# A change to a kernel

A Trainium2 kernel in Tile for eight cores. Each change is traced through the code before it is run; then its result is given, and at the end why.

## The inputs

From the reference program:

~~~python
kernel_name = 'mk_xattn_ffn_d1_seqx_r4_8b3185'
~~~

The reference program's inputs, by name, type and shape, before any split over the cores:

~~~text
x: bfloat16 [4, 512, 512]
ctx_512: bfloat16 [4, 512, 128]
L0_xattn_q_norm_w: bfloat16 [512]
L0_xattn_k_norm_w: bfloat16 [128]
L0_xattn_w_out: bfloat16 [512, 512]
L0_ffn_w_router: bfloat16 [512, 128]
L0_ffn_w_gate: bfloat16 [512, 2048]
L0_ffn_w_up: bfloat16 [512, 2048]
L0_ffn_w_down: bfloat16 [256, 512]
L0_ffn_amplitudes: bfloat16 [128, 8, 2]
L0_ffn_expert_scale: bfloat16 [128]
L0_ffn_shared_w_gate: bfloat16 [512, 512]
L0_ffn_shared_w_up: bfloat16 [512, 512]
L0_ffn_shared_w_down: bfloat16 [512, 512]
~~~

## The kernel

This version passes the check below.

~~~python
from contextlib import ExitStack
import ml_dtypes
import numpy as np
import concourse.bass as bass
from concourse import mybir
from concourse.libnrt import PhysicalAddress, logical_to_physical_core_id
from concourse.replica_groups import get_dma_mask_from_physical
BF = mybir.dt.bfloat16
F32 = mybir.dt.float32
ALU = mybir.AluOpType
ACT = mybir.ActivationFunctionType
P = 128
GROUP = [list(range(8))]
E = mybir.EngineType
BOUND2 = 75.0**2
ARRIVAL = (0, 2, 1, 3)
def input_shard_spec():
    return {
        "x": (("core_a", "core_b"), None, None),
        "ctx_512": (("core_a", "core_b"), None, None),
    }
def _tables():
    inv = 1.0 / 10000.0 ** (np.arange(0, 32, 2, dtype=np.float32) / 32.0)
    f = np.outer(np.arange(512, dtype=np.float32), inv)
    cos = np.concatenate([np.cos(f), np.cos(f)], -1)
    sin = np.concatenate([-np.sin(f), np.sin(f)], -1)
    q = np.zeros((2, P, 321), np.float32)
    i = np.arange(64)
    for h in range(2):
        for j in range(2):
            t = 2 * (128 * j + np.arange(P)) + h
            q[h, :, j * 64 : j * 64 + 32] = cos[t]
            q[h, :, j * 64 + 32 : j * 64 + 64] = sin[t]
        q[h, :, 256] = 2 * np.arange(P) + h
        q[h, :, 257:321] = 2 * i[None, :] + h >= np.arange(P)[:, None]
        q[h, :, 128:192] = np.where(2 * i[None, :] + h >= np.arange(P)[:, None], 0.0, -1e30)
    k = np.zeros((P, 256 + 128), np.float32)
    for kt in range(4):
        t = 128 * kt + np.arange(P)
        k[:, kt * 64 : kt * 64 + 32] = cos[t]
        k[:, kt * 64 + 32 : kt * 64 + 64] = sin[t]
    k[:, 256:] = np.eye(P)
    return q.astype(ml_dtypes.bfloat16), k.astype(ml_dtypes.bfloat16)
def kernel(tc, ins, outs):
    nc = tc.nc
    V, S, G, T, SP = nc.vector, nc.scalar, nc.gpsimd, nc.tensor, nc.sync
    out = outs[0]
    qt_np, kt_np = _tables()
    qtab = nc.inline_tensor(qt_np, name="qtab")
    ktab = nc.inline_tensor(kt_np, name="ktab")
    itab = nc.inline_tensor(np.tile(np.arange(256, dtype=np.float32), (P, 1)).astype(ml_dtypes.bfloat16), name="itab")
    pid = SP.partition_id()
    par = pid & 1
    with (
        tc.tile_pool(name="const", bufs=1) as cst,
        tc.tile_pool(name="w", bufs=1) as wp,
        tc.tile_pool(name="work", bufs=2) as wk,
        tc.tile_pool(name="ps", bufs=2, space=bass.MemoryType.PSUM) as pp,
    ):
        ctx = cst.tile([P, 4, P], BF, name="ctx")
        S.dma_start(out=ctx[:], in_=ins["ctx_512"][0].rearrange("(k p) c -> p k c", p=P))
        wkn = cst.tile([P, P], BF, name="wkn")
        S.dma_start(out=wkn[:], in_=ins["L0_xattn_k_norm_w"][:].unsqueeze(0).to_broadcast([P, P]))
        kc = cst.tile([P, 384], BF, name="kc")
        S.dma_start(out=kc[:], in_=ktab[:, :])
        wq = cst.tile([P, 512], BF, name="wq")
        S.dma_start(out=wq[:], in_=ins["L0_xattn_q_norm_w"][:].unsqueeze(0).to_broadcast([P, 512]))
        x = cst.tile([P, 2, 512], BF, name="x")
        xv = ins["x"][0].rearrange("(j p two) c -> two p j c", two=2, p=P)
        for j in range(2):
            SP.dma_start(out=x[:, j], in_=xv[bass.ds(par, 1)].squeeze(0)[:, j])
        qc = cst.tile([P, 321], BF, name="qc")
        SP.dma_start(out=qc[:], in_=qtab[bass.ds(par, 1)].squeeze(0))
        wr = wp.tile([P, 4, P], BF, name="wr")
        SP.dma_start(out=wr[:], in_=ins["L0_ffn_w_router"].rearrange("(a p) c -> p a c", p=P))
        wo = wp.tile([P, 4, 512], BF, name="wo")
        SP.dma_start(out=wo[:], in_=ins["L0_xattn_w_out"].rearrange("(a p) c -> p a c", p=P))
        amp = cst.tile([P, 16], BF, name="amp")
        G.dma_start(out=amp[:], in_=ins["L0_ffn_amplitudes"].rearrange("e k t -> e (k t)"))
        esc = cst.tile([P, 1], BF, name="esc")
        G.dma_start(out=esc[:], in_=ins["L0_ffn_expert_scale"][:].unsqueeze(1))
        def wload(name, lo, hi, tname):
            t = wp.tile([P, 4, hi - lo], BF, name=tname)
            SP.dma_start(out=t[:], in_=ins[name].rearrange("(a p) c -> p a c", p=P)[:, :, lo:hi])
            return t
        sg = wload("L0_ffn_shared_w_gate", 0, 512, "sg")
        su = wload("L0_ffn_shared_w_up", 0, 512, "su")
        wg, wu = [], []
        for f in range(4):
            wg.append(wload("L0_ffn_w_gate", f * 512, f * 512 + 512, f"wg{f}"))
            wu.append(wload("L0_ffn_w_up", f * 512, f * 512 + 512, f"wu{f}"))
        sd = wp.tile([P, 4, 512], BF, name="sd")
        SP.dma_start(out=sd[:], in_=ins["L0_ffn_shared_w_down"].rearrange("(a p) c -> p a c", p=P))
        wd = wp.tile([P, 2, 512], BF, name="wd")
        SP.dma_start(out=wd[:], in_=ins["L0_ffn_w_down"].rearrange("(a p) c -> p a c", p=P))
        iot = cst.tile([P, 256], BF, name="iot")
        SP.dma_start(out=iot[:], in_=itab[:, :])
        ident = kc[:, 256:384]
        nhalf = cst.tile([P, 4], F32, name="nhalf")
        V.memset(nhalf[:], -0.5)
        va = cst.tile([P, 4, 4, 33], BF, name="va")
        V.memset(va[:, :, :, 32:33], 1.0)
        warm = cst.tile([P, 512], BF, name="warm")
        V.memset(warm[:], 0.0)
        ph = [cst.tile([P, 2, 4, P], BF, name=f"ph{i}") for i in range(2)]
        phv = [t[:].rearrange("p a n q -> p (a n) q") for t in ph]
        for t in phv:
            V.memset(t[:, :, 0:64], 0.0)
        kss = cst.tile([P, 4], F32, name="kss")
        junk = wk.tile([P, 512], BF, name="junk")
        rk = cst.tile([P, 4], F32, name="rk")
        kw = wk.tile([P, 4, 4, 32], BF, name="kw")
        kr = cst.tile([P, 4, P], BF, name="kr")
        kT = cst.tile([P, 512], BF, name="kT")
        kcos = kc[:, 0:256].rearrange("p (k s d) -> p k s d", k=4, s=2)
        kn2 = cst.tile([P, 4], F32, name="kn2")
        junk2 = wk.tile([P, 512], BF, name="junk2")
        def rope(src, dst, cos, sin, tag, eng=V):
            a, b = src.shape[1], src.shape[2]
            t1 = wk.tile([P, a, b, 32], BF, name=f"r1{tag}")
            t2 = wk.tile([P, a, b, 32], BF, name=f"r2{tag}")
            V.tensor_tensor(t1[:], src[:], cos.unsqueeze(2).to_broadcast([P, a, b, 32]), ALU.mult)
            yield
            eng.tensor_tensor(t2[:, :, :, 0:16], src[:, :, :, 16:32], sin[:, :, 0:16].unsqueeze(2).to_broadcast([P, a, b, 16]), ALU.mult)
            eng.tensor_tensor(t2[:, :, :, 16:32], src[:, :, :, 0:16], sin[:, :, 16:32].unsqueeze(2).to_broadcast([P, a, b, 16]), ALU.mult)
            yield
            if a == 1:
                t1v, t2v = (t[:].rearrange("p a (g n) d -> p (a g) n d", g=4) for t in (t1, t2))
            else:
                t1v, t2v = t1[:], t2[:]
            eng.tensor_tensor(dst, t1v, t2v, ALU.add)
        def key_rope():
            V.tensor_tensor(kw[:].rearrange("p a b c -> p a (b c)"), ctx[:], wkn[:].unsqueeze(1).to_broadcast([P, 4, P]), ALU.mult)
            for kt in range(4):
                S.activation(junk[:, kt * P : kt * P + P], ctx[:, kt, :], ACT.Square, scale=P**-0.5, accum_out=kss[:, kt : kt + 1])
            ropes = rope(kw, kr[:].rearrange("p a (b c) -> p a b c", b=4), kcos[:, :, 0, :], kcos[:, :, 1, :], "k", G)
            next(ropes)
            next(ropes)
            for kt in range(4):
                S.activation(junk2[:, 0:P], kw[:, kt].rearrange("p b c -> p (b c)"), ACT.Square, accum_out=kn2[:, kt : kt + 1])
            yield
            for _ in ropes:
                pass
            kps = pp.tile([P, 512], BF, name="kps", tag="f", bufs=4)
            for kt in range(4):
                T.transpose(kps[:, kt * P : kt * P + P], kr[:, kt, :], ident)
            S.copy(kT[:], kps[:])
            yield
        def key_scale():
            V.tensor_scalar(kss[:], kss[:], 1e-5, 32.0, ALU.add, ALU.mult)
            G.tensor_tensor(rk[:], kss[:], nhalf[:], ALU.pow)
        rqs = cst.tile([P, 2], F32, name="rqs")
        qn2 = cst.tile([P, 2], F32, name="qn2")
        qsq = cst.tile([P, 2, 512], BF, name="qsq")
        junk3 = wk.tile([P, 512], BF, name="junk3")
        qws = []
        qT = [cst.tile([P, 4, P], BF, name=f"qT{j}") for j in range(2)]
        def query(j):
            st = wk.tile([P, 6], F32, name="st")
            mv = wk.tile([P, 2], F32, name="mv")
            V.bn_stats(st[:], x[:, j, :])
            V.bn_aggr(mv[:], st[:])
            rq = rqs[:, j : j + 1]
            vv = wk.tile([P, 1], F32, name="vv")
            V.tensor_scalar(vv[:], mv[:, 1:2], 1.0 + 1e-5, 1e-10, ALU.mult, ALU.add)
            G.tensor_tensor(rq, vv[:], nhalf[:, 0:1], ALU.pow)
            yield
            qw = wk.tile([P, 1, 16, 32], BF, name="qw")
            qws.append(qw)
            V.scalar_tensor_tensor(qw[:].rearrange("p a b c -> p (a b c)"), x[:, j, :], mv[:, 0:1], wq[:], ALU.subtract, ALU.mult)
            yield
            qr = wk.tile([P, 4, 4, 32], BF, name="qr")
            qtb = qc[:, j * 64 : j * 64 + 64].rearrange("p (a s d) -> p a s d", a=1, s=2)
            ropes = rope(qw, qr[:].rearrange("p n g d -> p g n d"), qtb[:, :, 0, :], qtb[:, :, 1, :], "q")
            next(ropes)
            next(ropes)
            dg = wk.tile([P, P], BF, name="dg")
            V.tensor_scalar(dg[:], ident, rq, None, ALU.mult)
            for _ in ropes:
                pass
            yield
            qps = pp.tile([P, 512], F32, name="qps", tag="f", bufs=4)
            for n in range(4):
                T.matmul(qps[:, n * P : n * P + P], lhsT=qr[:, n].rearrange("p g d -> p (g d)"), rhs=dg[:], start=True, stop=True)
            yield
            (S.copy if j == 0 else V.tensor_copy)(qT[j][:].rearrange("p a b -> p (a b)"), qps[:])
            yield
        def query_square(j):
            qw = qws[j][:].rearrange("p a b c -> p (a b c)")
            G.tensor_tensor(qsq[:, j, :], qw, qw, ALU.mult)
        def query_norm(j):
            V.tensor_scalar(junk3[:], qsq[:, j, :], rqs[:, j : j + 1], 0.0, ALU.mult, ALU.add, accum_out=qn2[:, j : j + 1])
        mask = qc[:, 128:256]
        def fill(n):
            wps = pp.tile([P, 512], F32, name="wps", tag="f", bufs=4)
            for _ in range(n):
                T.matmul(wps[:], lhsT=warm[:, 0:P], rhs=warm[:], start=True, stop=True)
        def causal():
            sp = sps.tile([P, 2, 512], F32, name="sp", tag="s")
            for gi in range(2):
                T.matmul(sp[:, gi, :], lhsT=ident, rhs=mask.unsqueeze(1).to_broadcast([P, 4, P]), start=True, stop=False)
            return sp
        def products(j, kt, gp, sp=None):
            first = sp is None
            if first:
                sp = sps.tile([P, 2, 512], F32, name="sp", tag="s")
            for gi in range(2):
                r = slice(64 * gp + 32 * gi, 64 * gp + 32 * gi + 32)
                T.matmul(sp[:, gi, :], lhsT=kT[r, kt * P : kt * P + P], rhs=qT[j][r, :, :], start=first, stop=True)
            return sp
        def half_products(j, gp, preset):
            kt = 2 * j + 1
            sp = sps.tile([P, 2, 512], F32, name="sp", tag="s")
            if preset:
                for gi in range(2):
                    T.matmul(sp[:, gi, 0:256], lhsT=ident, rhs=mask[:, 0:64].unsqueeze(1).to_broadcast([P, 4, 64]), start=True, stop=False)
            for gi in range(2):
                r = slice(64 * gp + 32 * gi, 64 * gp + 32 * gi + 32)
                T.matmul(sp[:, gi, 0:256], lhsT=kT[r, kt * P : kt * P + P], rhs=qT[j][r, :, 64:P], start=not preset, stop=True)
            return sp
        def exps(kt, sp):
            pt = wk.tile([P, 2, 4, P], BF, name="pt", bufs=6)
            S.activation(pt[:].rearrange("p a n q -> p (a n q)"), sp[:].rearrange("p a c -> p (a c)"), ACT.Exp, scale=rk[:, kt : kt + 1])
            return pt
        def half_exps(j, gp, sp):
            S.activation(
                ph[gp][:, :, :, 64:P],
                sp[:, :, 0:256].rearrange("p a (n q) -> p a n q", n=4),
                ACT.Exp,
                scale=rk[:, 2 * j + 1 : 2 * j + 2],
            )
        def hide(pv):
            V.tensor_tensor(pv, pv, qc[:, 257:321].unsqueeze(1).to_broadcast([P, pv.shape[1], 64]), ALU.mult)
        def av_tiles():
            return [pp.tile([P, 8, 33], F32, name="av", tag="f", bufs=4) for _ in range(2)]
        def values(j, kt, gp, pt, av):
            half = kt == 2 * j + 1
            for gi in range(2):
                for n in range(4):
                    T.matmul(
                        av[gp][:, gi * 4 + n, :],
                        lhsT=ph[gp][:, gi, n, :] if half else pt[:, gi, n, :],
                        rhs=va[:, kt, 2 * gp + gi, :],
                        start=(kt == 0 and gi == 0 and n == 0),
                        stop=(half and gi == 1 and n == 3),
                        skip_group_check=True,
                    )
        def normalised(gp, av, ao, at):
            rec = wk.tile([P, 8], F32, name="rec")
            V.reciprocal(rec[:], av[gp][:, :, 32])
            V.tensor_tensor(
                ao[:, at : at + 256].rearrange("p (h d) -> p h d", h=8),
                av[gp][:, :, 0:32],
                rec[:].unsqueeze(2).to_broadcast([P, 8, 32]),
                ALU.mult,
            )
        def transposed(src, nblk, name, eng=None, at=0, between=None):
            tp = pp.tile([P, 512], BF, name="tp", tag="f", bufs=4)
            for b in range(nblk):
                if between and 2 * b == nblk:
                    between()
                T.transpose(tp[:, b * P : b * P + P], src[:, at + b * P : at + b * P + P], ident)
            dst = wk.tile([P, nblk, P], BF, name=name)
            (eng or S.copy)(dst[:].rearrange("p a b -> p (a b)"), tp[:, 0 : nblk * P])
            return dst
        def w_out_transposed(dst, cts=range(4), eng=None):
            for c in cts[::2]:
                wps = pp.tile([P, 2, 512], BF, name="wps", tag="f", bufs=4)
                for i in range(2):
                    for a in range(4):
                        T.transpose(wps[:, i, a * P : a * P + P], wo[:, a, (c + i) * P : (c + i) * P + P], ident)
                yield
                (eng or V).tensor_copy(dst[:, c : c + 2, :], wps[:])
        woT = wp.tile([P, 4, 512], BF, name="woT")
        def careful_attention():
            krs = wk.tile([P, 4, P], BF, name="krs", bufs=1)
            V.tensor_tensor(krs[:], kr[:], rk[:].unsqueeze(2).to_broadcast([P, 4, P]), ALU.mult)
            ksT = wk.tile([P, 512], BF, name="ksT", bufs=1)
            kp = pp.tile([P, 512], BF, name="kp", tag="f", bufs=4)
            for kt in range(4):
                T.transpose(kp[:, kt * P : kt * P + P], krs[:, kt, :], ident)
            S.copy(ksT[:], kp[:])
            tq = wk.tile([P, 1], F32, name="tq", bufs=1)
            V.tensor_copy(tq[:], qc[:, 256:257])
            pen = wk.tile([P, 256], F32, name="pen", bufs=1)
            V.tensor_scalar(pen[:], iot[:], tq[:], -1e30, ALU.is_gt, ALU.mult)
            aos = cst.tile([P, 2, 512], BF, name="aos")
            woS = wk.tile([P, 4, 512], BF, name="woS", bufs=1)
            for _ in w_out_transposed(woS):
                pass
            bank = pp.tile([P, 512], F32, name="bank", tag="f", bufs=4)
            tp, op = bank[:].bitcast(BF), bank[:, 256:288]
            with tc.For_i(0, 4, 1, hint_engines=()) as n:
                for j in range(2):
                    L = 256 * j + 256
                    qn = wk.tile([P, P], BF, name="qn")
                    V.tensor_copy(qn[:], qT[j][:, bass.ds(n, 1), :].rearrange("p a q -> p (a q)"))
                    for g in range(4):
                        r = slice(32 * g, 32 * g + 32)
                        T.matmul(bank[:, 0:L], lhsT=qn[r, :], rhs=ksT[r, 0:L], start=True, stop=True)
                        V.tensor_tensor(bank[:, L - 256 : L], bank[:, L - 256 : L], pen[:], ALU.add)
                        nm = wk.tile([P, 1], F32, name="snm")
                        V.tensor_reduce(nm[:], bank[:, 0:L], mybir.AxisListType.X, ALU.max, negate=True)
                        pr = wk.tile([P, 512], BF, name="spr")
                        dn = wk.tile([P, 1], F32, name="sdn")
                        S.activation(pr[:, 0:L], bank[:, 0:L], ACT.Exp, bias=nm[:], accum_out=dn[:])
                        V.reciprocal(dn[:], dn[:])
                        pT = wk.tile([P, 4, P], BF, name="spT")
                        for kt in range(L // P):
                            T.transpose(tp[:, kt * P : kt * P + P], pr[:, kt * P : kt * P + P], ident)
                        S.copy(pT[:, 0 : L // P, :].rearrange("p a b -> p (a b)"), tp[:, 0:L])
                        for kt in range(L // P):
                            T.matmul(op, lhsT=pT[:, kt, :], rhs=ctx[:, kt, g * 32 : g * 32 + 32], start=(kt == 0), stop=(kt == L // P - 1))
                        V.tensor_scalar(aos[:, j, bass.ds(n * 32 + g * 128, 32)], op, dn[:], None, ALU.mult)
            for j in range(2):
                aT = transposed(aos[:, j], 4, "aT")
                yp = pp.tile([P, 512], F32, name="syp", tag="f", bufs=4)
                for ct in range(4):
                    T.matmul(yp[:], lhsT=aT[:, ct, :], rhs=woS[:, ct, :], start=(ct == 0), stop=(ct == 3))
                V.tensor_tensor(x[:, j, :], yp[:], x[:, j, :], ALU.add)
                V.memset(qT[j][:], 0.0)
            V.tensor_copy(yp0[:], x[:, 0, :])
            stats(yp0, st0)
            V.memset(va[:, :, :, 0:32], 0.0)
            for t in av1:
                V.memset(t[:], 0.0)
            for t in pts:
                V.memset(t[:], 1.0)
            for t in sp1:
                V.memset(t[:], 0.0)
        def residual(j):
            yp = pp.tile([P, 512], F32, name="yp", tag="f", bufs=4)
            T.matmul(yp[:], lhsT=ident, rhs=x[:, j, :], start=True, stop=False)
            return yp
        def outproj(yp, aT, cts=range(4)):
            for i, ct in enumerate(cts):
                T.matmul(yp[:], lhsT=aT[:, i, :], rhs=woT[:, ct, :], start=False, stop=(ct == 3))
        def stat_tiles():
            return [wk.tile([P, n], F32, name=f"ln{n}{i}") for i, n in enumerate((6, 2, 1, 1))]
        def stats(yp, tiles):
            st, mv, vv, rs = tiles
            V.bn_stats(st[:], yp[:])
            V.bn_aggr(mv[:], st[:])
            V.tensor_scalar(vv[:], mv[:, 1:2], 1e-5, None, ALU.add)
            G.tensor_tensor(rs[:], vv[:], nhalf[:, 0:1], ALU.pow)
        def normed(yp, tiles, parts=1):
            _, mv, _, rs = tiles
            xn = wk.tile([P, 512], BF, name="xn2")
            for i in range(parts):
                c = slice(i * 512 // parts, (i + 1) * 512 // parts)
                V.tensor_scalar(xn[:, c], yp[:, c], mv[:, 0:1], rs[:], ALU.subtract, ALU.mult)
            return xn
        def mm4(ps, xT, w, c=slice(0, 512)):
            for ct in range(4):
                T.matmul(ps, lhsT=xT[:, ct, :], rhs=w[:, ct, c], start=(ct == 0), stop=(ct == 3))
        def router_logits(xT, exp=True):
            lp = pp.tile([P, P], F32, name="lp", tag="f", bufs=4)
            mm4(lp[:], xT, wr, slice(0, P))
            t8 = wk.tile([P, 8], F32, name="t8")
            V.max(t8[:], lp[:])
            nm = wk.tile([P, 1], F32, name="nm")
            V.tensor_scalar(nm[:], t8[:, 0:1], -1.0, None, ALU.mult)
            ee = wk.tile([P, P], F32, name="ee")
            zz = wk.tile([P, 1], F32, name="zz")
            if exp:
                S.activation(ee[:], lp[:], ACT.Exp, bias=nm[:], accum_out=zz[:])
            else:
                V.tensor_scalar(nm[:], nm[:], 0.5, None, ALU.mult)
                th = wk.tile([P, P], F32, name="th")
                S.activation(th[:], lp[:], ACT.Tanh, bias=nm[:], scale=0.5)
                dn = wk.tile([P, P], F32, name="dn")
                V.tensor_scalar(dn[:], th[:], -1.0, 1.0, ALU.mult, ALU.add)
                V.reciprocal(dn[:], dn[:])
                V.scalar_tensor_tensor(ee[:], th[:], 1.0, dn[:], ALU.add, ALU.mult, accum_out=zz[:])
            return lp, t8, ee, zz
        def router_top(lp, t8, ee, zz):
            em = wk.tile([P, P], BF, name="em")
            s4 = wk.tile([P, 1], F32, name="s4")
            V.scalar_tensor_tensor(em[:], lp[:], t8[:, 3:4], ee[:], ALU.is_ge, ALU.mult, accum_out=s4[:])
            V.scalar_tensor_tensor(zz[:], zz[:], 1e-8, s4[:], ALU.mult, ALU.add)
            V.reciprocal(zz[:], zz[:])
            return em, zz
        def router_mix(em, zz):
            emT = transposed(em, 1, "emT")
            yield
            cp = pp.tile([P, 8], F32, name="cp", tag="f", bufs=4)
            T.matmul(cp[:], lhsT=emT[:, 0, :], rhs=mix[:], start=True, stop=True)
            cc = wk.tile([P, 8], F32, name="cc")
            V.tensor_scalar(cc[:], cp[:], zz[:], None, ALU.mult)
            yield cc
        def pieces(t, n):
            return [((o // P) % 2, t[:, o : o + P]) for o in range(0, n, P)]
        class Ffn:
            def __init__(self, yp, xT, split=False):
                self.yp, self.xT, self.acc, self.split = yp, xT, None, split
                self.sl = {}
                self.mxT = [wk.tile([P, P], BF, name=f"mxT{b}") for b in range(2)]
            def gate(self, f):
                g = gps.tile([P, 512], F32, name="g", tag="g")
                mm4(g[:], self.xT, wg[f])
                self.sl[f] = wk.tile([P, 512], BF, name="sl", bufs=3)
                S.activation(self.sl[f][:], g[:], ACT.Silu)
            def features(self, w):
                ps = gps.tile([P, 4, P], F32, name="ft", tag="g")
                for b in range(4):
                    for ct in range(4):
                        T.matmul(ps[:, b, :], lhsT=w[:, ct, b * P : b * P + P], rhs=self.xT[:, ct, :], start=(ct == 0), stop=(ct == 3))
                return ps
            def shared_gate(self):
                g = self.features(sg)
                self.ss = wk.tile([P, 4, P], BF, name="ss")
                S.activation(self.ss[:], g[:], ACT.Silu)
            def shared_up(self):
                u = self.features(su)
                self.shT = wk.tile([P, 4, P], BF, name="shT")
                V.tensor_tensor(self.shT[:], u[:], self.ss[:], ALU.mult)
            def up(self, f):
                u = gps.tile([P, 512], F32, name="u", tag="g")
                mm4(u[:], self.xT, wu[f])
                self.u = f, u
            def basis(self):
                f, u = self.u
                pr = wk.tile([P, 512], BF, name="pr", bufs=3)
                for kk in range(2):
                    c = slice(kk * 256, kk * 256 + 256)
                    self.weigh(pr[:, c], u[:, c], f, kk, c)
                if f == 0:
                    self.acc = pr
                else:
                    na = wk.tile([P, 512], BF, name="acc")
                    V.tensor_tensor(na[:], self.acc[:], pr[:], ALU.add)
                    self.acc = na
            def weigh(self, dst, u, f, kk, c):
                V.scalar_tensor_tensor(dst, u, self.cc[:, 2 * f + kk : 2 * f + kk + 1], self.sl[f][:, c], ALU.mult, ALU.mult)
            def folded(self):
                h = wk.tile([P, 256], BF, name="fold")
                V.tensor_tensor(h[:], self.acc[:, 0:256], self.acc[:, 256:512], ALU.add)
                return h
            def last(self):
                us = [gps.tile([P, 512], F32, name="u", tag="g") for _ in range(2)]
                prs = []
                for kk in range(2):
                    c = slice(kk * 256, kk * 256 + 256)
                    mm4(us[kk][:, c], self.xT, wu[3], c)
                h = self.folded()
                pr = wk.tile([P, 256], BF, name="pl0")
                self.weigh(pr[:], us[0][:, 0:256], 3, 0, slice(0, 256))
                self.mix_in(pieces(h, 256), first=True)
                self.mix_in(pieces(pr, 256))
                for b in range(2):
                    pb = wk.tile([P, P], BF, name=f"pl1{b}")
                    c = slice(256 + b * P, 256 + b * P + P)
                    self.weigh(pb[:], us[1][:, c], 3, 1, c)
                    self.mix_in([(b, pb[:])], last=True)
                    self.mix_out(b, S.copy if b == 0 else V.tensor_copy)
            def shared_down(self):
                for b in range(4):
                    T.matmul(self.yp[:], lhsT=self.shT[:, b, :], rhs=sd[:, b, :], start=False, stop=False, skip_group_check=True)
            def mix_in(self, srcs, first=False, last=False):
                if first:
                    if self.split:
                        self.mp = [pp.tile([P, P], F32, name="mp", tag="f", bufs=4)[:] for _ in range(2)]
                    else:
                        mp = pp.tile([P, 2, P], F32, name="mp", tag="f", bufs=4)
                        self.mp = [mp[:, b, :] for b in range(2)]
                n = len(srcs)
                for i, (b, src) in enumerate(srcs):
                    T.matmul(self.mp[b], lhsT=src, rhs=ident, start=first and (self.split or i == 0), stop=last and i >= n - 2, skip_group_check=True)
            def mix_out(self, b, copy):
                copy(self.mxT[b][:], self.mp[b])
            def down(self):
                for b in range(2):
                    T.matmul(self.yp[:], lhsT=self.mxT[b][:], rhs=wd[:, b, :], start=False, stop=(b == 1), skip_group_check=True)
            def result(self):
                y = [wk.tile([P, 256], BF, name=f"y{i}") for i in range(2)]
                V.tensor_copy(y[0][:], self.yp[:, 0:256])
                S.copy(y[1][:], self.yp[:, 256:512])
                return y
            def residue(self):
                self.yr = wk.tile([P, 512], F32, name="yr")
                S.copy(self.yr[:], self.yp[:])
            def last_down(self):
                y = []
                for i in range(2):
                    c = slice(i * 256, i * 256 + 256)
                    ps = gps.tile([P, 512], F32, name="ld", tag="g")
                    for b in range(2):
                        T.matmul(ps[:, 0:256], lhsT=self.mxT[b][:], rhs=wd[:, b, c], start=(b == 0), stop=(b == 1))
                    y.append(wk.tile([P, 256], BF, name=f"yl{i}"))
                    V.tensor_tensor(y[i][:], ps[:, 0:256], self.yr[:, c], ALU.add)
                return y
        ov = out.rearrange("b (j p t) c -> j p b t c", j=2, t=2)
        every = [[cst.tile([P, 2, 512], BF, name=f"every{j}{b}") for b in range(4)] for j in range(2)]
        def route(src, dst):
            ps, pd = (logical_to_physical_core_id(c, 0) for c in (src, dst))
            pa = PhysicalAddress.from_phys(pd)
            return pa.pnc, pa.rid, get_dma_mask_from_physical(ps, pd)
        def gather(ys):
            slots = [t for e in every for t in e]
            with tc.collective(replica_groups=GROUP, shared_outs=[t[:] for t in slots], sems=5) as cc:
                groups = [(cc.sems[0], ARRIVAL, 0)] + [(cc.sems[1 + b], (b,), 1) for b in ARRIVAL]
                for j, y in enumerate(ys):
                    for arm in tc.SwitchCoreId([E.Pool], n=128):
                        me, base = arm.logical, arm.logical - arm.logical % 8
                        if me == base:
                            if j == 0:
                                cc.wait_entry_barrier(synchronizes=[t[:] for t in slots])
                            for sem, bs, jj in groups:
                                if jj == j:
                                    total = sum(2 * route(base + r, base)[2].bit_count() for b in bs for r in (2 * b, 2 * b + 1) if r)
                                    cc.wait_inc(sem, total, acquire=[every[j][b][:] for b in bs])
                        else:
                            tid, rid, mask = route(me, base)
                            b, h = divmod(me - base, 2)
                            for i in range(2):
                                cc.remote_dma(
                                    every[j][b][:, h, i * 256 : i * 256 + 256],
                                    y[i][:],
                                    remote_sem=cc.sems[0 if j == 0 else 1 + b],
                                    pid=tid,
                                    routing_id=rid,
                                    dma_engine_mask=mask,
                                )
                    with tc.If(pid == 0):
                        for i in range(2):
                            SP.dma_start(out=ov[j, :, 0, 0, i * 256 : i * 256 + 256], in_=y[i][:])
                        SP.dma_start(out=ov[j, :, 0, 1], in_=every[j][0][:, 1])
                        for b in ARRIVAL[1:]:
                            SP.dma_start(out=ov[j, :, b], in_=every[j][b][:])
        pools = ExitStack()
        sps = pools.enter_context(tc.tile_pool(name="sps", bufs=2, space=bass.MemoryType.PSUM))
        with tc.manual_schedule(engines={E.PE, E.Activation, E.DVE, E.Pool}):
            fill(11)
            ks, q0, q1 = key_rope(), query(0), query(1)
            next(ks)
            next(q0)
            next(q0)
            sp = [causal() for gp in range(2)]
            fill(1)
            next(ks)
            key_scale()
            G.tensor_copy(va[:, :, :, 0:32], ctx[:].rearrange("p k (g d) -> p k g d", g=4))
            a2 = cst.tile([P, 16], F32, name="a2")
            G.tensor_tensor(a2[:], amp[:], amp[:], ALU.mult)
            next(q0)
            next(q0)
            w0, w2 = w_out_transposed(woT, (0, 1)), w_out_transposed(woT, (2, 3))
            next(w0)
            next(q0)
            next(q1)
            next(q1)
            next(q1)
            p00 = [exps(0, products(0, 0, gp, sp[gp])) for gp in range(2)]
            next(w2)
            half_exps(0, 0, half_products(0, 0, True))
            query_square(0)
            query_square(1)
            next(q1)
            for _ in w0:
                pass
            next(q1)
            half_exps(0, 1, half_products(0, 1, False))
            for _ in w2:
                pass
            yp0 = residual(0)
            q10 = exps(0, products(1, 0, 0))
            av0 = av_tiles()
            values(0, 0, 0, p00[0], av0)
            values(0, 1, 0, None, av0)
            q11 = exps(0, products(1, 0, 1))
            hide(phv[1][:, :, 64:P])
            query_norm(0)
            ao = [cst.tile([P, 256], BF, name=f"ao0{gp}") for gp in range(2)]
            ao1 = cst.tile([P, 512], BF, name="ao1")
            rk2 = cst.tile([P, 4], F32, name="rk2")
            V.tensor_tensor(rk2[:], rk[:], rk[:], ALU.mult)
            mx2 = cst.tile([P, 2], BF, name="mx2")
            V.tensor_tensor(rk2[:], rk2[:], kn2[:], ALU.mult)
            normalised(0, av0, ao[0], 0)
            query_norm(1)
            V.tensor_tensor(qn2[:], qn2[:], rqs[:], ALU.mult)
            values(0, 0, 1, p00[1], av0)
            values(0, 1, 1, None, av0)
            V.tensor_reduce(mx2[:, 0:1], qn2[:], mybir.AxisListType.X, ALU.max)
            V.tensor_reduce(mx2[:, 1:2], rk2[:], mybir.AxisListType.X, ALU.max)
            q20 = exps(1, products(1, 1, 0))
            normalised(1, av0, ao[1], 0)
            bps = pp.tile([1, 2, P], F32, name="bps", tag="f", bufs=4)
            for i in range(2):
                T.matmul(bps[:, i, :], lhsT=mx2[:, i : i + 1], rhs=ident, start=True, stop=True)
            aTa = transposed(ao[0], 2, "aTa", V.tensor_copy)
            s21 = products(1, 1, 1)
            aTb = transposed(ao[1], 2, "aTb", V.tensor_copy)
            q21 = exps(1, s21)
            outproj(yp0, aTa, (0, 1))
            s30 = products(1, 2, 0)
            outproj(yp0, aTb, (2, 3))
            bmx = cst.tile([1, 2], F32, name="bmx")
            V.tensor_reduce(bmx[:], bps[:], mybir.AxisListType.X, ALU.max)
            safe = cst.tile([1, 1], mybir.dt.int32, name="safe")
            V.tensor_scalar(safe[:], bmx[:, 0:1], bmx[:, 1:2], BOUND2, ALU.mult, ALU.is_le)
            q30 = exps(2, s30)
            pk = cst.tile([P, 8], F32, name="pk")
            a2v = a2[:].rearrange("p (k t) -> p k t", t=2)
            V.tensor_tensor(pk[:], a2v[:, :, 0], a2v[:, :, 1], ALU.add)
            psum_ = cst.tile([P, 1], F32, name="psum_")
            V.tensor_reduce(psum_[:], pk[:], mybir.AxisListType.X, ALU.add)
            V.tensor_scalar(psum_[:], psum_[:], 1e-8, None, ALU.add)
            st0 = stat_tiles()
            stats(yp0, st0)
            hide(q30[:].rearrange("p a n q -> p (a n) q")[:, :, 0:64])
            av1 = av_tiles()
            values(1, 0, 0, q10, av1)
            values(1, 0, 1, q11, av1)
            fill(1)
            ok = nc.values_load(safe[0:1, 0:1], min_val=0, max_val=1)
            s31 = products(1, 2, 1)
            pts = [q20, q21, q30]
            sp1 = [s31]
            with tc.If(ok == 0, preferred_fallthrough_block=False):
                careful_attention()
            q31 = exps(2, s31)
            xn0 = normed(yp0, st0, 2)
            half_exps(1, 0, half_products(1, 0, False))
            values(1, 1, 0, q20, av1)
            values(1, 1, 1, q21, av1)
            values(1, 2, 0, q30, av1)
            fill(1)
            half = []
            xT0 = transposed(xn0, 4, "xT", V.tensor_copy, between=lambda: half.append(half_products(1, 1, False)))
            half_exps(1, 1, half[0])
            r0 = router_logits(xT0)
            hide(q31[:].rearrange("p a n q -> p (a n) q")[:, :, 0:64])
            for gp in range(2):
                hide(phv[gp][:, :, 64:P])
            V.reciprocal(psum_[:], psum_[:])
            escf = cst.tile([P, 1], F32, name="escf")
            V.tensor_copy(escf[:], esc[:])
            mix = cst.tile([P, 8], BF, name="mix")
            V.tensor_scalar(mix[:], pk[:], psum_[:], escf[:], ALU.mult, ALU.mult)
            pools.close()
            gps = pools.enter_context(tc.tile_pool(name="gps", bufs=4, space=bass.MemoryType.PSUM))
            f0 = Ffn(yp0, xT0)
            f0.shared_gate()
            values(1, 2, 1, q31, av1)
            for gp in range(2):
                values(1, 3, gp, None, av1)
                normalised(gp, av1, ao1, 256 * gp)
            e0 = router_top(*r0)
            f0.shared_up()
            yp1 = residual(1)
            f0.gate(0)
            m0 = router_mix(*e0)
            next(m0)
            aT1 = transposed(ao1, 4, "aT")
            f0.gate(1)
            f0.cc = next(m0)
            f0.up(0)
            f0.basis()
            outproj(yp1, aT1)
            st1 = stat_tiles()
            stats(yp1, st1)
            f0.up(1)
            f0.basis()
            f0.gate(2)
            xn1 = normed(yp1, st1)
            f0.up(2)
            f0.basis()
            f0.shared_down()
            xT1 = transposed(xn1, 4, "xT")
            f0.gate(3)
            r1 = router_logits(xT1, exp=False)
            f0.up(3)
            f0.basis()
            h0 = f0.folded()
            e1 = router_top(*r1)
            f1 = Ffn(yp1, xT1, split=True)
            f1.shared_gate()
            f1.shared_up()
            f1.gate(0)
            f1.up(0)
            f0.mix_in(pieces(h0, 256), first=True, last=True)
            for b in range(2):
                f0.mix_out(b, S.copy)
            m1 = router_mix(*e1)
            next(m1)
            f0.down()
            f1.cc = next(m1)
            f1.basis()
            y0 = f0.result()
            f1.gate(1)
            f1.up(1)
            f1.basis()
            f1.shared_down()
            f1.residue()
            f1.gate(2)
            f1.up(2)
            f1.basis()
            f1.gate(3)
            f1.last()
            y1 = f1.last_down()
        gather([y0, y1])
        pools.close()
~~~

## The check

Each version is built for the chip and then run in the instruction-level simulator with its race detector on. The run must end, and the outputs must be finite and agree with the reference within bounds. A version can fail by a data race, a semaphore race, a deadlock, NaN or inf, wrong values, a read of memory that it has not written, or a refusal by the build. The simulator fills memory that was never written with NaN and refuses most reads of bytes that still belong to an earlier tile. Tile gives a tile its slot at its first write; tiles of one tag take their slots in the order in which the code first writes them, while other ready work may be reordered; a deadlock over slots is found when the kernel is built. The race detector takes semaphore waits and drains, with what follows from them, as order. Queue order serves between TensorE's matmuls and transposes, except in the row-tile case below; on another engine it does not order a compute instruction's write after an earlier compute instruction's read, whatever the distance. It also counts as data races, when nothing orders them, two engines on one PSUM bank and 32-partition quadrant, reads included; two matmuls from different row tiles of one tiling mode into one bank and quadrant; and two Pool instructions in which different Q7 cores both read or both write the same 16 partitions, the cores being counted from each operand's start partition. A wait on an engine's compute instruction covers its earlier compute instructions. Most reads of SBUF or PSUM bytes last written under another tensor's name are refused, padding included.

## Change 1, to the kernel above

~~~diff
--- before.py
+++ after.py
@@ -263,33 +263,32 @@
             dst = wk.tile([P, nblk, P], BF, name=name)
             (eng or S.copy)(dst[:].rearrange("p a b -> p (a b)"), tp[:, 0 : nblk * P])
             return dst
-        def w_out_transposed(dst, cts=range(4), eng=None):
+        def w_out_transposed(dst, cts=range(4), bank=None):
             for c in cts[::2]:
-                wps = pp.tile([P, 2, 512], BF, name="wps", tag="f", bufs=4)
+                wps = bank or pp.tile([P, 2, 512], BF, name="wps", tag="f", bufs=4)[:]
                 for i in range(2):
                     for a in range(4):
                         T.transpose(wps[:, i, a * P : a * P + P], wo[:, a, (c + i) * P : (c + i) * P + P], ident)
                 yield
-                (eng or V).tensor_copy(dst[:, c : c + 2, :], wps[:])
+                V.tensor_copy(dst[:, c : c + 2, :], wps)
         woT = wp.tile([P, 4, 512], BF, name="woT")
         def careful_attention():
             krs = wk.tile([P, 4, P], BF, name="krs", bufs=1)
             V.tensor_tensor(krs[:], kr[:], rk[:].unsqueeze(2).to_broadcast([P, 4, P]), ALU.mult)
             ksT = wk.tile([P, 512], BF, name="ksT", bufs=1)
-            kp = pp.tile([P, 512], BF, name="kp", tag="f", bufs=4)
+            bank = pp.tile([P, 512], F32, name="bank", tag="f", bufs=4)
+            tp, op = bank[:].bitcast(BF), bank[:, 256:288]
             for kt in range(4):
-                T.transpose(kp[:, kt * P : kt * P + P], krs[:, kt, :], ident)
-            S.copy(ksT[:], kp[:])
+                T.transpose(tp[:, kt * P : kt * P + P], krs[:, kt, :], ident)
+            S.copy(ksT[:], tp[:, 0:512])
             tq = wk.tile([P, 1], F32, name="tq", bufs=1)
             V.tensor_copy(tq[:], qc[:, 256:257])
             pen = wk.tile([P, 256], F32, name="pen", bufs=1)
             V.tensor_scalar(pen[:], iot[:], tq[:], -1e30, ALU.is_gt, ALU.mult)
             aos = cst.tile([P, 2, 512], BF, name="aos")
             woS = wk.tile([P, 4, 512], BF, name="woS", bufs=1)
-            for _ in w_out_transposed(woS):
+            for _ in w_out_transposed(woS, bank=tp.rearrange("p (i c) -> p i c", i=2)):
                 pass
-            bank = pp.tile([P, 512], F32, name="bank", tag="f", bufs=4)
-            tp, op = bank[:].bitcast(BF), bank[:, 256:288]
             with tc.For_i(0, 4, 1, hint_engines=()) as n:
                 for j in range(2):
                     L = 256 * j + 256
@@ -313,21 +312,20 @@
                             T.matmul(op, lhsT=pT[:, kt, :], rhs=ctx[:, kt, g * 32 : g * 32 + 32], start=(kt == 0), stop=(kt == L // P - 1))
                         V.tensor_scalar(aos[:, j, bass.ds(n * 32 + g * 128, 32)], op, dn[:], None, ALU.mult)
             for j in range(2):
-                aT = transposed(aos[:, j], 4, "aT")
-                yp = pp.tile([P, 512], F32, name="syp", tag="f", bufs=4)
+                aT = wk.tile([P, 4, P], BF, name="saT")
                 for ct in range(4):
-                    T.matmul(yp[:], lhsT=aT[:, ct, :], rhs=woS[:, ct, :], start=(ct == 0), stop=(ct == 3))
-                V.tensor_tensor(x[:, j, :], yp[:], x[:, j, :], ALU.add)
+                    T.transpose(tp[:, ct * P : ct * P + P], aos[:, j, ct * P : ct * P + P], ident)
+                S.copy(aT[:].rearrange("p a b -> p (a b)"), tp[:, 0:512])
+                for ct in range(4):
+                    T.matmul(bank[:], lhsT=aT[:, ct, :], rhs=woS[:, ct, :], start=(ct == 0), stop=(ct == 3))
+                V.tensor_tensor(x[:, j, :], bank[:], x[:, j, :], ALU.add)
                 V.memset(qT[j][:], 0.0)
             V.tensor_copy(yp0[:], x[:, 0, :])
-            stats(yp0, st0)
             V.memset(va[:, :, :, 0:32], 0.0)
-            for t in av1:
+            for t in ao + [s110]:
                 V.memset(t[:], 0.0)
-            for t in pts:
+            for t in (q10, q11):
                 V.memset(t[:], 1.0)
-            for t in sp1:
-                V.memset(t[:], 0.0)
         def residual(j):
             yp = pp.tile([P, 512], F32, name="yp", tag="f", bufs=4)
             T.matmul(yp[:], lhsT=ident, rhs=x[:, j, :], start=True, stop=False)
@@ -548,77 +546,69 @@
             next(w0)
             next(q0)
             next(q1)
+            query_square(0)
             next(q1)
             next(q1)
+            query_square(1)
             p00 = [exps(0, products(0, 0, gp, sp[gp])) for gp in range(2)]
             next(w2)
             half_exps(0, 0, half_products(0, 0, True))
-            query_square(0)
-            query_square(1)
             next(q1)
             for _ in w0:
                 pass
+            query_norm(0)
             next(q1)
             half_exps(0, 1, half_products(0, 1, False))
-            for _ in w2:
-                pass
-            yp0 = residual(0)
             q10 = exps(0, products(1, 0, 0))
+            rk2 = cst.tile([P, 4], F32, name="rk2")
+            mx2 = cst.tile([P, 2], BF, name="mx2")
+            V.tensor_tensor(rk2[:], rk[:], rk[:], ALU.mult)
+            query_norm(1)
+            V.tensor_tensor(rk2[:], rk2[:], kn2[:], ALU.mult)
+            V.tensor_tensor(qn2[:], qn2[:], rqs[:], ALU.mult)
+            V.tensor_reduce(mx2[:, 1:2], rk2[:], mybir.AxisListType.X, ALU.max)
+            V.tensor_reduce(mx2[:, 0:1], qn2[:], mybir.AxisListType.X, ALU.max)
+            hide(phv[1][:, :, 64:P])
             av0 = av_tiles()
             values(0, 0, 0, p00[0], av0)
             values(0, 1, 0, None, av0)
-            q11 = exps(0, products(1, 0, 1))
-            hide(phv[1][:, :, 64:P])
-            query_norm(0)
-            ao = [cst.tile([P, 256], BF, name=f"ao0{gp}") for gp in range(2)]
-            ao1 = cst.tile([P, 512], BF, name="ao1")
-            rk2 = cst.tile([P, 4], F32, name="rk2")
-            V.tensor_tensor(rk2[:], rk[:], rk[:], ALU.mult)
-            mx2 = cst.tile([P, 2], BF, name="mx2")
-            V.tensor_tensor(rk2[:], rk2[:], kn2[:], ALU.mult)
-            normalised(0, av0, ao[0], 0)
-            query_norm(1)
-            V.tensor_tensor(qn2[:], qn2[:], rqs[:], ALU.mult)
-            values(0, 0, 1, p00[1], av0)
-            values(0, 1, 1, None, av0)
-            V.tensor_reduce(mx2[:, 0:1], qn2[:], mybir.AxisListType.X, ALU.max)
-            V.tensor_reduce(mx2[:, 1:2], rk2[:], mybir.AxisListType.X, ALU.max)
-            q20 = exps(1, products(1, 1, 0))
-            normalised(1, av0, ao[1], 0)
             bps = pp.tile([1, 2, P], F32, name="bps", tag="f", bufs=4)
             for i in range(2):
                 T.matmul(bps[:, i, :], lhsT=mx2[:, i : i + 1], rhs=ident, start=True, stop=True)
+            q11 = exps(0, products(1, 0, 1))
+            ao = [cst.tile([P, 256], BF, name=f"ao0{gp}") for gp in range(2)]
+            ao1 = cst.tile([P, 512], BF, name="ao1")
+            bmx = cst.tile([1, 2], F32, name="bmx")
+            V.tensor_reduce(bmx[:], bps[:], mybir.AxisListType.X, ALU.max)
+            normalised(0, av0, ao[0], 0)
+            safe = cst.tile([1, 1], mybir.dt.int32, name="safe")
+            V.tensor_scalar(safe[:], bmx[:, 0:1], bmx[:, 1:2], BOUND2, ALU.mult, ALU.is_le)
+            values(0, 0, 1, p00[1], av0)
+            values(0, 1, 1, None, av0)
+            s110 = products(1, 1, 0)
+            normalised(1, av0, ao[1], 0)
+            yp0 = residual(0)
+            fill(1)
+            ok = nc.values_load(safe[0:1, 0:1], min_val=0, max_val=1)
+            with tc.If(ok == 0, preferred_fallthrough_block=False):
+                careful_attention()
+            q20 = exps(1, s110)
             aTa = transposed(ao[0], 2, "aTa", V.tensor_copy)
+            for _ in w2:
+                pass
             s21 = products(1, 1, 1)
             aTb = transposed(ao[1], 2, "aTb", V.tensor_copy)
             q21 = exps(1, s21)
             outproj(yp0, aTa, (0, 1))
-            s30 = products(1, 2, 0)
             outproj(yp0, aTb, (2, 3))
-            bmx = cst.tile([1, 2], F32, name="bmx")
-            V.tensor_reduce(bmx[:], bps[:], mybir.AxisListType.X, ALU.max)
-            safe = cst.tile([1, 1], mybir.dt.int32, name="safe")
-            V.tensor_scalar(safe[:], bmx[:, 0:1], bmx[:, 1:2], BOUND2, ALU.mult, ALU.is_le)
-            q30 = exps(2, s30)
-            pk = cst.tile([P, 8], F32, name="pk")
-            a2v = a2[:].rearrange("p (k t) -> p k t", t=2)
-            V.tensor_tensor(pk[:], a2v[:, :, 0], a2v[:, :, 1], ALU.add)
-            psum_ = cst.tile([P, 1], F32, name="psum_")
-            V.tensor_reduce(psum_[:], pk[:], mybir.AxisListType.X, ALU.add)
-            V.tensor_scalar(psum_[:], psum_[:], 1e-8, None, ALU.add)
+            q30 = exps(2, products(1, 2, 0))
             st0 = stat_tiles()
             stats(yp0, st0)
-            hide(q30[:].rearrange("p a n q -> p (a n) q")[:, :, 0:64])
             av1 = av_tiles()
             values(1, 0, 0, q10, av1)
             values(1, 0, 1, q11, av1)
-            fill(1)
-            ok = nc.values_load(safe[0:1, 0:1], min_val=0, max_val=1)
+            hide(q30[:].rearrange("p a n q -> p (a n) q")[:, :, 0:64])
             s31 = products(1, 2, 1)
-            pts = [q20, q21, q30]
-            sp1 = [s31]
-            with tc.If(ok == 0, preferred_fallthrough_block=False):
-                careful_attention()
             q31 = exps(2, s31)
             xn0 = normed(yp0, st0, 2)
             half_exps(1, 0, half_products(1, 0, False))
@@ -633,6 +623,12 @@
             hide(q31[:].rearrange("p a n q -> p (a n) q")[:, :, 0:64])
             for gp in range(2):
                 hide(phv[gp][:, :, 64:P])
+            pk = cst.tile([P, 8], F32, name="pk")
+            a2v = a2[:].rearrange("p (k t) -> p k t", t=2)
+            V.tensor_tensor(pk[:], a2v[:, :, 0], a2v[:, :, 1], ALU.add)
+            psum_ = cst.tile([P, 1], F32, name="psum_")
+            V.tensor_reduce(psum_[:], pk[:], mybir.AxisListType.X, ALU.add)
+            V.tensor_scalar(psum_[:], psum_[:], 1e-8, None, ALU.add)
             V.reciprocal(psum_[:], psum_[:])
             escf = cst.tile([P, 1], F32, name="escf")
             V.tensor_copy(escf[:], esc[:])
~~~

### Trace

1. Hunks in order.
   - `w_out_transposed`: `eng` becomes `bank`, an optional PSUM view; the copy is fixed on V.
   - `careful_attention` head: `kp` (tag "f") goes. `bank`, `tp`, `op` are made earlier and serve the key transposes and the `woS` transposes.
   - `careful_attention` tail: `transposed(...)` and `syp` (both tag "f") give way to `tp`/`bank` plus an SBUF tile `saT`. `stats` is dropped. The memsets now cover `ao`, `s110`, `q10`, `q11`.
   - Schedule: the squares and `query_norm` move up; `rk2`, `mx2`, `bps`, `bmx`, `safe` move before the second key tile; `yp0` is made later. The If sits before `q20`, and the drain of `w2` comes after the If.
   - `pk` and `psum_` move to just before the reciprocal.

2. Banks. Tag "f" has 4 slots of one bank; "s" has 2 slots of two banks; 4 + 4 = 8, the whole of PSUM. The drain of `w2` now comes late, so its `wps` stays live from `next(w2)` past the If. Does "f" run out? First writes in order: fill, fill, kps, qps0, wps(w0), wps(w2), qps1, av0[0], bps, av0[1], yp0, fill, bank, tp(aTa), tp(aTb), av1 twice.
   - At `av0[1]`, first written after `bps`: wps(w2), av0[0], bps, av0[1] make 4. The w0 copy and the `qT[1]` copy come earlier on their engines, so both other slots are released.
   - At `yp0`: bps is released by the `bmx` reduce and av0[0] by `normalised(0, ...)`, both earlier on V. That leaves a slot for yp0 and one for fill, even if av0[1] is still held.
   - At `bank`: only wps(w2) and yp0 are needed, av0[1] being released by `normalised(1, ...)`.
   - After the If, `aTa`'s tp makes three live. The `w2` drain then frees one, so yp0, av1 twice and one moving slot match the later code.
   Slots come from a free pool, not by rotation: yp0 outlives many later "f" tiles already. No cycle here.

3. "s" slots: causal 0 and 1 are consumed by `p00`. half(0,0) and half(0,1) take their places, then products(1,0,0) after `half_exps(0, 0, ...)` and products(1,0,1) after `half_exps(0, 1, ...)`. `s110` follows `q10`. At the If `s110` holds one slot; the other frees with `q11`, issued before the If. `s21` follows in it, and the products for kt=2 wait for `q20`, which precedes them on S. Closed.

4. Queue cycles. V runs w0 copy, `query_norm(0)`, copy of `qT[1]`. The norm waits on Pool's square(0), which needs `qw` 0 from V, already issued. Pool's queue before it holds the key rope, the powers and `rq` for j=1, whose V inputs are earlier. square(1) is issued after `qw` 1. V then reaches the `mx2` reduces and `hide(phv[1])`, which waits on `half_exps(0, 1, ...)`, fed by PE work issued earlier. PE runs values for gp 0, then `bps` waiting on `mx2`, then products. V's `bmx` waits on `bps`, and nothing before `bps` on PE waits on a later V instruction. Closed.

5. Who writes each moved read first? `query_square(0)` follows the first `next(q1)`, with `qws[0]` appended. `query_square(1)` follows the third `next(q1)`, and `qws[1]` is appended in the second. `rk2` reads `rk` (from `key_scale`) and `kn2` (four accumulators in `key_rope`). `qn2` has both columns written by the two norms before its multiplication by `rqs`. Both columns of `mx2` are written before `bps`. `hide(phv[1])` precedes `values(0, 1, 1, ...)`. `pk` reads `a2`, written on Pool long before. All are written under their own names.

6. `wps = bank or pp.tile(...)[:]`: without an argument the tile view is taken, and the copy uses `wps` as an access pattern of shape [128,2,512] either way. With the argument, `tp` is [128,1024] bf16, and `(i c)` with i=2 gives [128,2,512], one 2 KiB bank. The truth test on an access pattern is builder behaviour not shown; an object is true by default. This remains a small risk.

7. Reuse of `bank`. Four transposes write tp 0..511, and S copies those same columns. The `woS` loop then writes all 8 blocks for c=0, V copies 1024 columns, and c=2 writes them again. In the loop, scores use `bank[:, 0:L]`; tp 0..511 is float columns 0..255 and `op` columns 256..287, disjoint. In the tail, transposes fill tp 0..511, S reads, four matmuls over 512 columns overwrite with `start=(ct == 0)`, and V adds into `x`. Every turn touches one tile, so Tile's dependency tracking orders PE against S or V, and by bank. Are two row tiles in one bank unordered? Between row group g and g+1 come the V and S reads and the full-height transposes that depend on them. Closed. The bf16 transposes fill aligned pairs at unit step, which the Trainium skill's PSUM page gives as landing each element at its own address.

8. Does the careful branch still replace everything?
   - Query tile 0: `ao` is zeroed after both `normalised` calls, so aTa and aTb are zero. `yp0` is overwritten with the new `x[:, 0]`.
   - `outproj(yp0, ...)` uses `start=False`. The residual with `start=True` set the bits on all 512 columns. The Trainium skill's PSUM page states that Vector writes neither set nor clear the bits, so adding zero keeps x.
   - woT blocks 2 and 3 are copied before `outproj`, after the If, in both branches.
   - Query tile 1: `qT[1]` is zero, so later scores are 0 and exponentials 1. `q10` and `q11`, computed earlier, become 1; `s110` becomes 0, so `q20` is 1. `va` values are 0 and its ones column stays 1, so denominators are positive and `ao1` is 0.
   - `residual(1)` comes later and reads the new `x[:, 1]`.
   - `stats` runs once, after the If, on the final `yp0`.
   Is a polluted `ph` left over? Columns 64..127 are rewritten by `half_exps(1, ...)`, and columns 0..63 stay zero. Nothing stale survives.

9. The normal branch: is every previous operation kept? The masks on q30, q31 and both `ph` halves precede their `values`. `q30` is hidden before `values(1, 2, 0, ...)`. `outproj` halves (0,1) and (2,3) precede `stats`. `pt` has 6 slots: p00 twice, q10, q11, q20, q21; q30 takes a p00 slot, read by values for gp 0 and 1 already issued. Closed.

10. Names and space: `ao`, `s110`, `q10`, `q11` and `yp0` are bound before `careful_attention()` is called, and `st0` is no longer needed there. No call passes `eng` to `w_out_transposed`. `saT` adds 2 KiB per partition. The weights take about 55 KiB and the constants about 40, far below 208 KiB with the work pool. Operands stay legal: PSUM is read only by V and S, and Pool touches SBUF only.

11. Weighing. No step ends in a fault. The riskiest new access is the delayed read of the `w2` bank across the If; it closes because `bmx` and both `normalised` calls release three of the four "f" slots before `bank` is needed. Next comes accumulation onto `yp0` after V's overwrite, closed by `residual(0)` preceding the If. Remaining doubt lies in `bank or ...` and slot handling inside the If. The forecast is that it passes.

Verdict before the run: it passes the check (chance of passing: 83 in 100).

### Result

The version passed the check.

## Why change 1 passed

A near version deadlocked:

~~~text
concourse.bass_interp.DeadlockException: Deadlock detected!
Tile kp_421 (needed by I-417, BassTileConditionalBlock from kernel.py::592) is waiting for a slot of tag 'f' of pool 'ps' (bufs=4); only 2 of that tag's slots are held (by wps_300, yp_399), but this control-flow block can't start until as many are free as its body uses.
If the tiles on a line above must be live at the same time, raise bufs= for their tag or give some of them another tag.
Core 0, ins I-637, InstActivation from kernel.py::223 deadlocked waiting for instruction I-633, InstMemset from kernel.py::325 to complete in instruction I-637
[cut]
~~~

From that version to this one:

~~~diff
--- before.py
+++ after.py
@@ -264,12 +264,12 @@
             (eng or S.copy)(dst[:].rearrange("p a b -> p (a b)"), tp[:, 0 : nblk * P])
             return dst
-        def w_out_transposed(dst, cts=range(4), eng=None):
+        def w_out_transposed(dst, cts=range(4), bank=None):
             for c in cts[::2]:
-                wps = pp.tile([P, 2, 512], BF, name="wps", tag="f", bufs=4)
+                wps = bank or pp.tile([P, 2, 512], BF, name="wps", tag="f", bufs=4)[:]
                 for i in range(2):
                     for a in range(4):
                         T.transpose(wps[:, i, a * P : a * P + P], wo[:, a, (c + i) * P : (c + i) * P + P], ident)
                 yield
-                (eng or V).tensor_copy(dst[:, c : c + 2, :], wps[:])
+                V.tensor_copy(dst[:, c : c + 2, :], wps)
         woT = wp.tile([P, 4, 512], BF, name="woT")
         def careful_attention():
@@ -277,8 +277,9 @@
             V.tensor_tensor(krs[:], kr[:], rk[:].unsqueeze(2).to_broadcast([P, 4, P]), ALU.mult)
             ksT = wk.tile([P, 512], BF, name="ksT", bufs=1)
-            kp = pp.tile([P, 512], BF, name="kp", tag="f", bufs=4)
+            bank = pp.tile([P, 512], F32, name="bank", tag="f", bufs=4)
+            tp, op = bank[:].bitcast(BF), bank[:, 256:288]
             for kt in range(4):
-                T.transpose(kp[:, kt * P : kt * P + P], krs[:, kt, :], ident)
-            S.copy(ksT[:], kp[:])
+                T.transpose(tp[:, kt * P : kt * P + P], krs[:, kt, :], ident)
+            S.copy(ksT[:], tp[:, 0:512])
             tq = wk.tile([P, 1], F32, name="tq", bufs=1)
             V.tensor_copy(tq[:], qc[:, 256:257])
@@ -287,8 +288,6 @@
             aos = cst.tile([P, 2, 512], BF, name="aos")
             woS = wk.tile([P, 4, 512], BF, name="woS", bufs=1)
-            for _ in w_out_transposed(woS):
+            for _ in w_out_transposed(woS, bank=tp.rearrange("p (i c) -> p i c", i=2)):
                 pass
-            bank = pp.tile([P, 512], F32, name="bank", tag="f", bufs=4)
-            tp, op = bank[:].bitcast(BF), bank[:, 256:288]
             with tc.For_i(0, 4, 1, hint_engines=()) as n:
                 for j in range(2):
@@ -314,9 +313,11 @@
                         V.tensor_scalar(aos[:, j, bass.ds(n * 32 + g * 128, 32)], op, dn[:], None, ALU.mult)
             for j in range(2):
-                aT = transposed(aos[:, j], 4, "aT")
-                yp = pp.tile([P, 512], F32, name="syp", tag="f", bufs=4)
+                aT = wk.tile([P, 4, P], BF, name="saT")
                 for ct in range(4):
-                    T.matmul(yp[:], lhsT=aT[:, ct, :], rhs=woS[:, ct, :], start=(ct == 0), stop=(ct == 3))
-                V.tensor_tensor(x[:, j, :], yp[:], x[:, j, :], ALU.add)
+                    T.transpose(tp[:, ct * P : ct * P + P], aos[:, j, ct * P : ct * P + P], ident)
+                S.copy(aT[:].rearrange("p a b -> p (a b)"), tp[:, 0:512])
+                for ct in range(4):
+                    T.matmul(bank[:], lhsT=aT[:, ct, :], rhs=woS[:, ct, :], start=(ct == 0), stop=(ct == 3))
+                V.tensor_tensor(x[:, j, :], bank[:], x[:, j, :], ALU.add)
                 V.memset(qT[j][:], 0.0)
             V.tensor_copy(yp0[:], x[:, 0, :])
~~~

The change could most easily have broken at the conditional block's need for slots of tag "f" (`bufs=4`). The drain `for _ in w2: pass` now stands after the If, so its `wps` is held across the block, and `yp0 = residual(0)` holds a second slot. Two remain.

The near version's message states the rule: a control-flow block "can't start until as many are free as its body uses". Its holders are "wps_300, yp_399", and the tile waited for is `kp`. In that version the body made `kp`, the `wps` tiles of `w_out_transposed(woS)`, `bank`, the `tp` of `transposed` and `syp`. Two free slots did not satisfy it. How Tile counts a body's use is not printed, but here it exceeded the two that were free, and `wps_300` could only be released by the drain queued behind the block.

In the passing version the body makes one "f" tile: `bank = pp.tile([P, 512], F32, name="bank", tag="f", bufs=4)`. Key transposes, `woS` transposes (through `bank=tp.rearrange(...)`), scores and the final projection all use it, and `saT` lies in SBUF. The two held slots therefore leave enough. In the kernel before the change, `for _ in w2` ran before `yp0 = residual(0)`, so that `wps` was not held across the If. There `yp0` and the two `av1` tiles were held, all three of them also written by the body, and a body making the same "f" tiles as the near version's passed with at most one slot left. A body's use is therefore not simply the number of tiles it makes, and the printed lines do not show how the two cases come to differ.

On a chip. No chip run of this version is shown, and a pass in the simulator leaves that open.

The trace in hindsight. Steps 2 and 11 decided it, and the forecast was right. Step 2 counted the two holders across the If, `wps` of `w2` and `yp0`, the same pair that the near version's message names, and saw that the body needs only `bank`. It did not state that the block waits for all its slots before starting. Step 7 checked the reuse of that one bank.

Step 8's "Nothing stale survives" stands: with `qT[1]` and the `va` values zeroed and `x` updated, the memsets of `ao`, `q10`, `q11` and `s110` and the copy into `yp0` cover what was computed before the If and read after it, and the `ph` columns are rewritten. Steps 6 and 11 rested on a guess about `bank or ...`, which the pass settles, along with the doubt over slots inside the If.

To carry over. When a Tile conditional block moves, count the slots of each tag held across it by tiles released only after it: where the rest cover all the tiles of that tag that the block's body first writes, as here, the block has the slots it needs to start; where they do not, as in the near version, it may never start.
